# A change to a kernel

A Trainium2 kernel in raw Bass. Each change is traced through the code before it is run; then its result is given, and at the end why.

## The inputs

The reference program's inputs, by name, type and shape:

~~~text
x: float32 [8, 256, 128]
ctx_1024: float32 [8, 64, 128]
mask_1x1xSxS2_fk1: float32 [1, 1, 256, 64]
mask_BxSxS2_bk1: bool [8, 256, 64]
L0_xattn_wq: float32 [128, 128]
L0_xattn_bq: float32 [128]
L0_xattn_wk: float32 [128, 128]
L0_xattn_bk: float32 [128]
L0_xattn_wv: float32 [128, 128]
L0_xattn_bv: float32 [128]
L0_xattn_wo: float32 [128, 128]
L0_xattn_bo: float32 [128]
L0_ffn_n1_w: float32 [128]
L0_ffn_n2_w: float32 [128]
L0_ffn_wq: float32 [128, 128]
L0_ffn_wk: float32 [128, 128]
L0_ffn_wv: float32 [128, 128]
L0_ffn_wo: float32 [128, 128]
L0_ffn_qn_w: float32 [8]
L0_ffn_kn_w: float32 [8]
L0_ffn_gate_w: float32 [4, 128]
L0_ffn_e0_up: float32 [256, 128]
L0_ffn_e0_down: float32 [128, 256]
L0_ffn_e1_w1: float32 [256, 128]
L0_ffn_e1_w2: float32 [256, 128]
L0_ffn_e1_down: float32 [128, 256]
L0_ffn_e2_l1: float32 [256, 128]
L0_ffn_e2_l2: float32 [256, 256]
L0_ffn_e2_l3: float32 [256, 256]
L0_ffn_e2_l4: float32 [128, 256]
L0_ffn_e3_down: float32 [128, 128]
L0_ffn_e3_up: float32 [256, 128]
L0_ffn_e3_out: float32 [128, 256]
L1_xattn_wq: float32 [16, 128, 64]
L1_xattn_bq: float32 [16, 64]
L1_xattn_wk: float32 [16, 128, 64]
L1_xattn_bk: float32 [16, 64]
L1_xattn_wv: float32 [16, 128, 64]
L1_xattn_bv: float32 [16, 64]
L1_xattn_wo: float32 [1024, 128]
L1_xattn_bo: float32 [128]
L1_ffn_gate_w: float32 [128, 8]
L1_ffn_w1: float32 [8, 128, 512]
L1_ffn_w3: float32 [8, 128, 512]
L1_ffn_w2: float32 [8, 512, 128]
L2_xattn_Wq: float32 [128, 128]
L2_xattn_bq: float32 [128]
L2_xattn_Wk: float32 [128, 128]
L2_xattn_bk: float32 [128]
L2_xattn_Wv: float32 [128, 128]
L2_xattn_bv: float32 [128]
L2_xattn_Wo: float32 [128, 128]
L2_xattn_bo: float32 [128]
L2_ffn_Wg: float32 [8, 128]
L2_ffn_W1: float32 [8, 256, 128]
L2_ffn_W2: float32 [8, 256, 128]
L2_ffn_W3: float32 [8, 128, 256]
L3_xattn_w_cq: float32 [128]
L3_xattn_b_cq: float32 []
L3_xattn_w_c: float32 [128]
L3_xattn_b_c: float32 []
L3_xattn_w_q: float32 [128]
L3_xattn_b_q: float32 []
L3_xattn_W_l: float32 [128, 512]
L3_xattn_b_l: float32 [128]
L3_ffn_gate_w: float32 [64, 128]
L3_ffn_gate_bias: float32 [64]
L3_ffn_eg_w: float32 [64, 64, 128]
L3_ffn_eu_w: float32 [64, 64, 128]
L3_ffn_ed_w: float32 [64, 128, 64]
L3_ffn_sg_w: float32 [128, 128]
L3_ffn_su_w: float32 [128, 128]
L3_ffn_sd_w: float32 [128, 128]
~~~

## The kernel

This version passes the check below. Parts that the changes do not touch are left out, as marked.

~~~python
from contextlib import ExitStack
import concourse.bass as bass
from concourse import mybir
F32 = mybir.dt.float32
F32R = mybir.dt.float32r
BF16 = mybir.dt.bfloat16
U8 = mybir.dt.uint8
ALU = mybir.AluOpType
ACT = mybir.ActivationFunctionType
X = mybir.AxisListType.X
P = 128
B, S, D = 8, 256, 128
KEYS = 64
TILES = B * S // P
TPB = S // P
HEADS = 16
HD = D // HEADS
GROUP = 4
GROUPS = TILES // GROUP
BIG = 1.0e30
EPS_LN, EPS_RMS = 1.0e-5, 1.1920929e-07
KEEP = 32
def wait(eng, sem, value):
    if not isinstance(value, int) or value > 0:
        eng.wait_ge(sem, value)
def ds(i, n):
    return bass.ds(i * n, n)
# ... lines 28 to 30 left out
    def sb(self, name, shape, dt=F32):
        return self.stack.enter_context(self.nc.sbuf_tensor(self.tag + name, shape, dt))
    def ps(self, name, cols=512):
        return self.stack.enter_context(self.nc.psum_tensor(self.tag + name, [P, cols], F32))
    def sem(self, name):
        handle = self.stack.enter_context(self.nc.semaphore(self.tag + name))
        if self.tag:
            SPENT.append(handle.num)
        return handle
# ... lines 40 to 52 left out
def normalise(nc, tag, src, ident, root, out_T, center=True, second=None, out_natural=None, channel_scale=1.0,
# ... lines 54 to 56 left out
    with ExitStack() as stack:
# ... lines 58 to 65 left out
        ps_t = [m.ps(f"ps_t{i}") for i in range(2)]
        E = gate_w.shape[1] if gate_w is not None else 0
# ... lines 68 to 198 left out
HG = 4
ROWS = 3 * HG * HD
SUBSETS = HEADS // HG
PAIR = TPB * P
NA = 8 * HD + 8
def keep_busy(nc, bank, ones, times):
    for _ in range(times):
# ... lines 206 to 226 left out
        for row, part in ((0, 0), (32, 0 if out is self.q else 1), (64, 1 if out is self.q else 0)):
# ... lines 228 to 234 left out
def open_small(nc, tag, x, ident, root, zT, w, st, ctx2T, groupmask, takes, loads=None, arrived=None, ident_loaded=None,
               first=None):
# ... lines 237 to 244 left out
        ps_t = [m.ps(f"ps_t{i}") for i in range(2)]
# ... lines 246 to 254 left out
        cols = lambda g: slice(g * 512, (g + 1) * 512)
# ... lines 256 to 447 left out
def attend_small(nc, tag, x, w, st, ident, ident_r, groupmask, scale, ones_b, mask=None, loads=None):
    RING = 3
# ... lines 450 to 452 left out
        mx = [m.sb(f"mx{i}", [P, TPB, HEADS]) for i in range(2)]
# ... lines 454 to 457 left out
        ps_s = [m.ps(f"ps_s{i}") for i in range(2)]
        ps_t = [m.ps(f"ps_t{i}") for i in range(RING)]
        ps_o = m.ps("ps_o")
# ... lines 461 to 467 left out
        cols = lambda b: slice(b * PAIR, (b + 1) * PAIR)
# ... lines 469 to 536 left out
            def project(n):
                pe.wait_ge(onT_ready, n + 1)
                nc.tensor.matmul(ps_w[:, 0:P], onT[n % 2][:, :], w["wo"][:, :], start=True, stop=True)\
                    .then_inc(w_done, 1)
# ... lines 541 to 643 left out
            def add(n):
                dve.wait_ge(w_done, n + 1)
                dve.wait_ge(bias_added, n + 1)
                nc.vector.tensor_tensor(x[:, n, :], x[:, n, :], ps_w[:, 0:P], ALU.add).then_inc(x_done, 1)
# ... lines 648 to 686 left out
def attend_wide(nc, tag, x, w, zT, kT_all, vT_all, ident, neg, ident_b, loads=None):
    scale = 0.125
    with ExitStack() as stack:
# ... lines 690 to 695 left out
        mx = [m.sb(f"mx{i}", [P, HEADS]) for i in range(2)]
        den = [m.sb(f"den{i}", [P, HEADS]) for i in range(2)]
        pT = [m.sb(f"pT{i}", [P, 8, P]) for i in range(2)]
        ps_q = m.ps("ps_q", 1024)
        ps_s = m.ps("ps_s", 1024)
        ps_t = m.ps("ps_t", 1024)
        ps_v = m.ps("ps_v", 512)
        ps_o = m.ps("ps_o", 512)
# ... lines 704 to 809 left out
        def _(dve):
            def step(t, r, b):
# ... lines 812 to 833 left out
                if live(t, 4):
                    dve.wait_ge(o_done, t - 3)
                    dve.wait_ge(bias_added, t - 3)
                    row = x[:, bass.ds(t - 4, 1), :].rearrange("p a b -> p (a b)")
                    nc.vector.tensor_tensor(row, row, ps_o[:, 0:D], ALU.add).then_inc(x_done, 1)
            rotate(dve, step)
def project_self(nc, tag, w, zT, ident, q_all, k_all, v_all, eps_tile):
    HALF = TILES // 2
    with ExitStack() as stack:
# ... lines 843 to 848 left out
        ps_t = {n: [m.ps(f"ps_{n}{i}") for i in range(2)] for n in "qk"}
# ... lines 850 to 854 left out
        flat = lambda half: ms[:, half.start:half.stop, :].rearrange("p a b -> p (a b)")
# ... lines 856 to 858 left out
        def _(pe):
            def project(t):
                if t >= 2:
                    pe.wait_ge(ms_ready, t - 1)
                nc.tensor.matmul(ps_p[t % 2][:, 0:3 * D], zT[:, t * P:(t + 1) * P], w["wqkv"][:, :],
                                 start=True, stop=True).then_inc(p_done, 1)
# ... lines 865 to 882 left out
        def _(act):
# ... lines 884 to 893 left out
            def high(t):
# ... lines 895 to 923 left out
        def _(dve):
# ... lines 925 to 932 left out
            def low(t):
                dve.wait_ge(high_ready, t + 1)
                for n in "qk":
                    r = low_rows[n]
                    part = out_of[n][r, t, :, :].rearrange("p g c -> p (g c)")
# ... lines 938 to 949 left out
def attend_self(nc, tag, x2, w, q_all, k_all, v_all, ident, groupmask, causal, ident_b):
    scale = float(HD) ** -0.5
    NA = 8 * HD + 8
    CH = 12
    with ExitStack() as stack:
        m = Memory(nc, stack, tag)
        qs = [m.sb(f"qs{i}", [ROWS, HEADS // HG, P], F32R) for i in range(2)]
        keys = m.sb("keys", [ROWS, TPB, HEADS // HG, P])
# ... lines 958 to 960 left out
        mx = [m.sb(f"mx{i}", [P, 4]) for i in range(2)]
# ... lines 962 to 965 left out
        ps_s = [m.ps(f"ps_s{i}") for i in range(2)]
        ps_t = [m.ps(f"ps_t{i}") for i in range(2)]
        ps_o = [m.ps(f"ps_o{i}") for i in range(2)]
# ... lines 969 to 1019 left out
        def _(pool):
            def fill(b):
# ... lines 1022 to 1030 left out
                for kb in range(2):
                    out = vaug[kb][:, :, :].rearrange("p a (h c) -> p (a h) c", c=NA + HD)[:, :, 0:HD]
                    src = v_all[:, bass.ds(b * 2 + kb, 1), :].rearrange("p a (h d) -> p (a h) d", d=HD)
# ... lines 1034 to 1039 left out
        def _(pe):
            def step(n, r, b):
                if alive(n, 0):
# ... lines 1043 to 1050 left out
                    if r < 4:
                        keys = kbd[:, 4 * r:4 * r + 4, 0:P]
                        out3 = out[:, :].rearrange("p (h k) -> p h k", k=P)
                        diag, heads = out3, 4
                    else:
                        keys = kbd[:, 2 * (r - 4):2 * (r - 4) + 2, :]
# ... lines 1057 to 1094 left out
        def _(act):
            def step(n, r, b):
                if alive(n, 2):
                    act.wait_ge(t_done, n - 1)
                    wait(act, pv_done, n - 3)
                    nc.scalar.activation(pT[r % 2][:, :, :].rearrange("p a b -> p (a b)"), ps_t[r % 2][:, :],
                                         ACT.Copy).then_inc(pT_ready, 1)
                if alive(n, 0):
                    act.wait_ge(sub_done, n + 1)
                    nc.scalar.activation(sm[r % 3][:, :], sm[r % 3][:, :], ACT.Exp, scale=scale).then_inc(p_ready, 1)
                if found := finishing(TURN, r, b):
# ... lines 1106 to 1108 left out
                    nc.scalar.activation(onT[:, :], ps_w[:, 0:P], ACT.Copy).then_inc(onT_ready, 1)
            rotate_chunks(act, step, 8)
        @block.vector
        def _(dve):
# ... lines 1113 to 1115 left out
            for kb in range(2):
                ones = vaug[kb][:, :, 0:8 * (NA + 1)].rearrange("p a (h c) -> p a h c", c=NA + 1)
# ... lines 1118 to 1123 left out
            def step(n, r, b):
                if alive(n, 0):
                    heads = 4 if r < 4 else 2
                    dve.wait_ge(s_done, n + 1)
# ... lines 1128 to 1131 left out
                    nc.vector.tensor_tensor(sm[r % 3][:, :].rearrange("p (h k) -> p h k", h=heads), s3,
                                            mx[r % 2][:, 0:heads].unsqueeze(2).broadcast_to([P, heads, 512 // heads]),
                                            ALU.subtract).then_inc(sub_done, 1)
                if found := finishing(NORMALISE, r, b):
# ... lines 1136 to 1140 left out
                    dve.drain()
                    nc.vector.tensor_tensor(on[:, :].rearrange("p (a h d) -> p a h d", a=2, d=HD),
                                            halves[:, :, 0:8 * HD].rearrange("p a (h d) -> p a h d", d=HD),
                                            rden[:, :, :].unsqueeze(3).broadcast_to([P, 2, 8, HD]), ALU.mult)\
                        .then_inc(on_ready, 1)
                if found := finishing(ADD, r, b):
                    par, tile = found
                    dve.wait_ge(w_done, tile + 1)
# ... lines 1149 to 1309 stand in the diff
    rest, key = m.sb("g_rest", sh), m.sb("g_key", sh)
    mx, s1, s2 = m.sb("g_mx", [P, TILES]), m.sb("g_s1", [P, TILES]), m.sb("g_s2", [P, TILES])
    wide = lambda t: t[:, :].unsqueeze(2).broadcast_to(sh)
    ranks = rank[:, 0:E].unsqueeze(1).broadcast_to(sh)
    def first_of_max(values, out):
        nc.vector.tensor_reduce(mx[:, :], values, X, ALU.max)
        dve.drain()
        nc.vector.tensor_tensor(key[:, :, :], values, wide(mx), ALU.is_equal)
# ... lines 1318 to 1325 left out
    nc.vector.tensor_tensor(e[:, :, :], L[:, :, :], wide(mx), ALU.subtract).then_inc(dve_sem, 1)
# ... lines 1327 to 1346 left out
    last = nc.vector.tensor_tensor(G[:, :, :], sel[:, :, :], wide(s2), ALU.mult)
# ... lines 1348 to 1350 left out
class StreamedExperts:
    NAMES = ("w1", "w3", "w2")
    def __init__(self, nc, m, zero, E, NF, w1, w3, w2):
        self.nc, self.zero, self.E, self.NF, self.src = nc, zero, E, NF, (w1, w3, w2)
        slots = lambda n, dt: [m.sb(f"{n}_{i}", [P, NF * P], dt) for i in range(2)]
        self.raw = {n: slots(n, F32) for n in self.NAMES}
        self.high = {n: slots(n + "h", F32R) for n in self.NAMES}
        self.low = {n: slots(n + "l", F32R) for n in self.NAMES}
        self.loaded = [m.sem(f"w_loaded{i}") for i in range(2)]
        self.low_made = m.sem("low_made")
    def load(self, sp, p, e):
        for name, src in zip(self.NAMES, self.src):
            sp.dma_start(self.raw[name][e][:, :], src[bass.ds(p * 2 + e, 1)].rearrange("a p n -> p (a n)"))\
                .then_inc(self.loaded[e], 16)
    def split_step(self, pool, e, i):
        name = self.NAMES[i % 3]
        raw, high, low = (w[name][e][:, :] for w in (self.raw, self.high, self.low))
# ... lines 1368 to 1372 left out
        last = self.nc.gpsimd.tensor_tensor(low, raw, high, ALU.subtract)
# ... lines 1374 to 1387 left out
def experts_gated(nc, tag, x, z, L, rank, weights, ident, gates_dram, room, then_load=None):
    E, NF = weights.E, weights.NF
    U = 2 * GROUPS * NF
    K = 2 * GROUPS
    RING = 4
# ... lines 1393 to 1402 left out
    with ExitStack() as stack:
# ... lines 1404 to 1413 left out
        ps_a = [m.ps(f"ps_a{i}") for i in range(2)]
        ps_b = [m.ps(f"ps_b{i}") for i in range(2)]
        ps_y = [m.ps(f"ps_y{i}") for i in range(2)]
        ps_t = [m.ps(f"ps_t{i}") for i in range(2)]
# ... lines 1418 to 1431 left out
        def _(sp):
            def fetch_gate(p, k):
                src = gates_dram[bass.ds(p * 2 + k // GROUPS, 1), k % GROUPS * 512:(k % GROUPS + 1) * 512]
# ... lines 1435 to 1456 left out
            def add(p, k):
                pool.wait_ge(scale_done, p * K + k + 1)
                cols = slice(k % GROUPS * 512, (k % GROUPS + 1) * 512)
                nc.gpsimd.tensor_tensor(room[:, cols], room[:, cols], scaled[k % 2][:, :], ALU.add).then_inc(summed, 1)
# ... lines 1461 to 1533 left out
        def _(act):
# ... lines 1535 to 1544 left out
            def high(p, u):
# ... lines 1546 to 1598 left out
BATCH = 3
# ... lines 1600 to 1603 left out
class SortedWeights:
    RAW = 4
    def __init__(self, nc, m, NF, w1, w3, w2):
        self.nc, self.NF, self.src = nc, NF, (w1, w3, w2)
        self.F = NF * P
        self.span = 2 * self.F
        self.raw = [m.sb(f"raw{i}", [P, 3 * self.F]) for i in range(self.RAW)]
        self.high, self.low, self.down = (m.sb(n, [P, SORT_E * self.span], F32R) for n in ("high", "low", "down"))
        self.loaded = [m.sem(f"loaded{i}") for i in range(self.RAW)]
        self.high_made, self.low_made = m.sem("high_made"), m.sem("low_made")
    def load(self, sp, e):
        for i, src in enumerate(self.src):
# ... lines 1616 to 1624 left out
    def views(self, e):
        raw = self.raw[e % self.RAW]
        cols = slice(e * self.span, (e + 1) * self.span)
# ... lines 1628 to 1630 left out
    def make_high(self, act, e):
        up, down, high, _, down_high, _ = self.views(e)
        act.wait_ge(self.loaded[e % self.RAW], 48 * (e // self.RAW + 1))
        self.nc.scalar.activation(high, up, ACT.Copy)
        self.nc.scalar.activation(down_high, down, ACT.Copy).then_inc(self.high_made, 1)
    def make_low(self, dve, e):
        up, down, high, low, down_high, down_low = self.views(e)
        dve.wait_ge(self.high_made, e + 1)
        self.nc.vector.tensor_tensor(low, up, high, ALU.subtract)
        self.nc.vector.tensor_tensor(down_low, down, down_high, ALU.subtract).then_inc(self.low_made, 1)
def experts_sorted(nc, tag, x, L, rank, sort, weights, ident, rows, drams, prefilled, signals, then_load=None):
    NF, F = weights.NF, weights.F
    E = SORT_E
    CELLS = TILES * E
# ... lines 1645 to 1647 left out
    with ExitStack() as stack:
        m = Memory(nc, stack, tag)
        sh = [P, TILES, E]
        first, second, rest, key, place = (m.sb(n, sh) for n in ("first", "second", "rest", "key", "place"))
        chosen = m.sb("chosen", sh, BF16)
        mx1, mx2, top, share1, share2 = (m.sb(n, [P, TILES]) for n in ("mx1", "mx2", "top", "share1", "share2"))
# ... lines 1654 to 1667 left out
        part = [m.sb(f"part{i}", [P, D]) for i in range(2)]
# ... lines 1669 to 1683 left out
        ps_r, ps_c = ps_z[:, 0:CELLS], ps_y[:, 0:CELLS]
# ... lines 1685 to 1696 left out
        def _(sp):
# ... lines 1698 to 1707 left out
            for g in range(GROUPS):
                for k in range(PICKS):
                    first_row = k * B * S + g * GROUP * P
                    src = y_dram[first_row:first_row + GROUP * P, :].rearrange("(t p) d -> p t d", p=P)
# ... lines 1712 to 1743 left out
        def _(pe):
            pe.wait_ge(chosen_ready, 1)
            cells = chosen[:, :, :].rearrange("p t e -> p (t e)")
            nc.tensor.matmul(ps_c, sort["ones"], cells, start=True, stop=True)
            nc.tensor.matmul(ps_r, sort["upper"], cells, start=True, stop=False, skip_group_check=True)
            for t in range(1, TILES):
                last = nc.tensor.matmul(ps_r[:, t * E:], sort["ones"], cells[:, 0:CELLS - t * E], start=False,
                                        stop=t == TILES - 1, skip_group_check=True)
# ... lines 1752 to 1779 left out
            def down(j, off):
# ... lines 1781 to 1783 left out
                for f in range(NF):
                    hh, hl = (t[j % 2][:, f * P:(f + 1) * P] for t in (h_high, h_low))
                    both, one = (weights.down[:, bass.ds(off + f * 2 * D, n)] for n in (2 * D, D))
# ... lines 1787 to 1841 left out
        def _(dve):
            wide = lambda t: t[:, :].unsqueeze(2).broadcast_to(sh)
# ... lines 1844 to 1937 left out
def experts_mixed(nc, tag, x, x2, w, zT, L, rank):
    HID = ("a0", "a1", "u0", "u1", "b0", "b1", "g0", "v0", "g1", "v1", "c0", "c1", "d0", "p0", "p1")
    ORDER = HID[:13] + ("y0", "p0", "p1", "y1", "y2", "y3")
    ACT_OPS = ("a0", "a1", "u0", "u1", "b0", "b1", "g0", "g1", "c0", "c1", "d0", "p0", "p1")
    NB = 5
# ... lines 1943 to 1946 left out
    with ExitStack() as stack:
# ... lines 1948 to 1957 left out
        bank = {n: ps_h[i % NB] for i, n in enumerate(HID)}
# ... lines 1959 to 2001 left out
        def _(act):
            act.wait_ge(logits_shifted, 1)
            e_flat = gate_exp[:, :, :].rearrange("p a b -> p (a b)")
            nc.scalar.activation(e_flat, e_flat, ACT.Exp).then_inc(gates_exp, 1)
# ... lines 2006 to 2013 left out
        def _(dve):
            top2_gates(nc, m, dve, gates_exp, logits_shifted, L, gate_exp, G, 4, rank, 1.0e-8)
            def group(g):
# ... lines 2017 to 2025 left out
                for e in range(4):
                    dve.wait_ge(down_done, g * 4 + e + 1)
                    for j in range(GROUP):
                        row = x2[:, bass.ds(g * GROUP + j, 1), KEEP:D].rearrange("p a b -> p (a b)")
                        last = nc.vector.scalar_tensor_tensor(
                            out=row, in0=ps_y[e % 2][:, j * D + KEEP:(j + 1) * D],
                            scalar=G[:, bass.ds(g * GROUP + j, 1), e], in1=row, op0=ALU.mult, op1=ALU.add)
                    last.then_inc(added, 1)
                    dve.drain()
            first_then_others(dve, group)
            nc.vector.tensor_tensor(x[:, :, :], x[:, :, :], x2[:, :, :], ALU.add)
class ManyExperts:
    PIECES = 4
# ... lines 2039 to 2067 stand in the diff
    BLOCKS = (E * W) // P + 1
    SHARED = BLOCKS - 1
    PAIRS = E // 2
    SLOTS = 4
    SENTINEL = 3.0e38
    turned_gates = room[0:E, :]
    with ExitStack() as stack:
        m = Memory(nc, stack, tag)
        s = [m.sb(f"s{i}", [P, 512]) for i in range(3)]
        h = [m.sb(f"h{i}", [P, 512]) for i in range(3)]
        h_parts = [[m.sb(f"h_{part}{i}", [P, 512], F32R) for part in ("high", "low")] for i in range(3)]
        y = m.sb("y", [P, 512])
        gate = [m.sb(f"gate{i}", [P, 512]) for i in range(SLOTS)]
# ... lines 2081 to 2087 stand in the diff
        ps_b = [m.ps(f"ps_b{i}") for i in range(3)]
        ps_g = m.ps("ps_g")
        ps_y = m.ps("ps_y")
        gate_loaded = [m.sem(f"gate_loaded{i}") for i in range(SLOTS)]
        gates_stored = [m.sem(f"gates_stored{g}") for g in range(GROUPS)]
        (scores_ready, gates_ready, gates_turned, gates_out, a_done, b_done, s_ready, h_ready, g_ready, high_ready,
         low_ready, down_done, y_out, y_turned, added) = (m.sem(n) for n in (
             "scores_ready", "gates_ready", "gates_turned", "gates_out", "a_done", "b_done", "s_ready", "h_ready",
# ... lines 2096 to 2114 left out
        def _(sp):
            def fetch(g, pair):
                for e in range(2):
                    src = gates_dram[2 * pair + e:2 * pair + e + 1, ds(g, 512)].partition_broadcast(W)
                    sp.dma_start(gate[pair % SLOTS][e * W:(e + 1) * W, :], src).then_inc(gate_loaded[pair % SLOTS], 16)
            def group(g):
                for pair in range(PAIRS):
                    if pair >= SLOTS or not isinstance(g, int):
                        sp.wait_ge(g_ready, g * PAIRS + pair - SLOTS + 1)
# ... lines 2124 to 2131 left out
        def _(pe):
# ... lines 2133 to 2140 left out
            def step(n, c, g):
                if alive(n, 0):
# ... lines 2143 to 2146 left out
                    for bank, w, done in ((ps_a, weights.gate, a_done), (ps_b, weights.up, b_done)):
                        three_passes(nc, bank[c % 3][:, :], [part[:, cols] for part in w], rhs).then_inc(done, 1)
# ... lines 2149 to 2165 left out
        def _(act):
# ... lines 2167 to 2185 left out
            def high(n, c, g, lag):
# ... lines 2187 to 2206 left out
        def _(dve):
            flat = lambda a: a.rearrange("p a b -> p (a b)")
# ... lines 2209 to 2244 left out
            def step(n, c, g):
                if alive(n, 0):
                    dve.wait_ge(s_ready, n + 1)
                    dve.wait_ge(b_done, n + 1)
# ... lines 2249 to 2251 left out
                if alive(n, 1):
                    k, _ = of(c, g, 1)
                    dve.wait_ge(high_ready, n)
                    nc.vector.tensor_tensor(h_parts[k % 3][1][:, :], h[k % 3][:, :], h_parts[k % 3][0][:, :],
                                            ALU.subtract).then_inc(low_ready, 1)
# ... lines 2257 to 2264 left out
def arrive(nc, sem, value):
    with nc.Block() as block:
        @block.sync
        def _(sp):
            sp.wait_ge(sem, value)
def build(nc, A, out):
    with ExitStack() as top:
        m = Memory(nc, top)
        x = m.sb("x", [P, TILES, D])
        zT = m.sb("zT", [P, TILES * P])
        ident = m.sb("ident", [P, P])
# ... lines 2276 to 2278 left out
        until = m.sb("until", [P, SORT_E, SORT_E])
        starts = m.sb("starts", [1, BLOCKS])
        blank = m.sb("blank", [P, ROW])
        prefilled = m.sem("prefilled")
        groupmask = m.sb("groupmask", [ROWS, HG])
        ones = m.sb("ones", [1, P])
        zero = m.sb("zero", [P, 1])
# ... lines 2286 to 2292 stand in the diff
        two_way = {n: m.sb("L3" + n, sh) for n, sh in (
            ("w_cq", [P, 1]), ("w_c", [P, 1]), ("w_q", [P, 1]), ("b_cq", [P, 1]), ("b_c", [P, 1]), ("b_q", [P, 1]),
            ("wl", [P, 4, D]), ("b_l", [P, D]))}
        gate1, gate2 = m.sb("gate1", [P, 8]), m.sb("gate2", [P, 8])
        gate3 = m.sb("gate3", [P, 64])
        bias3 = m.sb("bias3", [P, 64])
        x_loaded = [m.sem(f"x_loaded{g}") for g in range(GROUPS)]
        ident_loaded, soonest_loaded, first_loaded, soon_loaded, later_loaded = (m.sem(n) for n in (
            "ident_loaded", "soonest_loaded", "first_loaded", "soon_loaded", "later_loaded"))
        stored = m.sem("stored")
        sorted_dram = [nc.dram_tensor(f"sorted{i}", (BLOCKS * P, ROW), F32).ap() for i in range(1)]
        y_dram = [nc.dram_tensor(f"sorted_y{i}", (PICKS * B * S, D), F32).ap() for i in range(1)]
        drams = list(zip(sorted_dram, y_dram))
        signals = [(m.sem(f"scattered{i}"), [m.sem(f"y_stored{i}_{r}") for r in range(4)]) for i in range(1)]
# ... lines 2307 to 2309 left out
        gates_dram = nc.dram_tensor("gates_by_expert", (64, B * S), F32).ap()
# ... lines 2311 to 2343 left out
        ctx_rows = mf.sb("ctx_rows", [P, B * KEYS // P, D])
        whole = lambda tile: tile[tuple(slice(None) for _ in tile.shape)]
        soonest = [(ctx_rows, A["ctx"].rearrange("(t p) d -> p t d", p=P)), (small0["wk"], A["L0wk"]),
                   (small0["bk"], A["L0bk"]), (small0["wq"], A["L0wq"]), (small0["bq"], A["L0bq"])]
        first = [(t, A["L0" + k]) for k, t in small0.items() if k in ("wv", "bv")]
        first += [(takes, A["takes"]), (eye2, A["eye2"]), (mask0, A["mask0"].rearrange("(t p) k -> p t k", p=P)),
                  (groupmask, A["groupmask"]), (causal, A["causal"]), (upper, A["upper"]),
# ... lines 2351 to 2357 stand in the diff
        later += [(gate2, A["gate2"]), (gate3, A["gate3"]), (bias3, A["bias3"])]
        with nc.Block() as block:
            @block.sync
            def _(sp):
                for g in range(GROUPS):
                    tiles = slice(g * GROUP, (g + 1) * GROUP)
                    sp.dma_start(x[:, tiles, :], A["x"].rearrange("(t p) d -> p t d", p=P)[:, tiles, :])\
                        .then_inc(x_loaded[g], 16)
                    if g == 0:
                        sp.dma_start(ident[:, :], A["ident"]).then_inc(ident_loaded, 16)
            @block.scalar
            def _(act):
                for tile, src in soonest:
                    act.dma_start(tile[tuple(slice(None) for _ in tile.shape)], src).then_inc(soonest_loaded, 16)
# ... lines 2372 to 2381 left out
        def load(tiles, loaded, blanks=()):
            def program(sp):
                for tile, src in tiles:
                    sp.dma_start(whole(tile), src).then_inc(loaded, 16)
                for dram in blanks:
                    sp.dma_start(dram.rearrange("(b p) c -> p b c", p=P),
                                 blank[:, :].unsqueeze(1).broadcast_to([P, BLOCKS, ROW])).then_inc(prefilled, 16)
            return program
        idn = ident[:, :]
# ... lines 2391 to 2440 left out
        with ExitStack() as stack:
            mw = Memory(nc, stack, "w1_")
            weights = SortedWeights(nc, mw, 4, A["L1w1"], A["L1w3"], A["L1w2"])
# ... lines 2444 to 2455 left out
        many = ManyExperts(nc, m, 66 * 64, A["L3eg"], A["L3eu"], A["L3ed"])
        with ExitStack() as stack:
            mw = Memory(nc, stack, "w2_")
            weights = StreamedExperts(nc, mw, zero[:, 0:1], 8, 2, A["L2w1"], A["L2w3"], A["L2w2"])
            z = [mw.sb(n, [P, TILES * P], F32R) for n in ("z_high", "z_low")]
            normalise(nc, "n7_", x, idn, root_ln, zT, gate_w=gate2, logits=logits[8], then=ACT.Exp, parts=z,
                      loads=weights.first_loads, meanwhile=weights.first_splits)
            experts_gated(nc, "e2_", x, z, logits[8], rank, weights, idn, gates_dram, zT,
                          lambda sp: many.load_piece(sp, 0))
# ... lines 2465 to 2471 stand in the diff
        experts_many(nc, "e3_", x, z, logits[64], bias3[:, :], many, idn,
                     gates_dram, zT)
        finish()
def lay_out(i):
    import numpy as np
    c = lambda a: np.ascontiguousarray(a)
    rows = lambda v: c(np.broadcast_to(v.reshape(1, -1), (P, v.size)))
# ... lines 2479 to 2541 left out
~~~

## The check

Each version is built for the chip and then run in the instruction-level simulator with its race detector on. The run must end, and the outputs must be finite and agree with the reference within bounds. A version can fail by a data race, a semaphore race, a deadlock, NaN or inf, wrong values, a read of memory that it has not written, or a refusal by the build. The simulator fills memory that was never written with NaN and refuses most reads of bytes that still belong to an earlier tile.

## Change 1, to the kernel above

~~~diff
--- before.py
+++ after.py
@@ -1149,161 +1149,205 @@
                     row = x2[:, bass.ds(tile, 1), KEEP:D].rearrange("p a b -> p (a b)")
                     nc.vector.tensor_tensor(row, row, ps_w[:, P + KEEP:2 * P], ALU.add).then_inc(x_done, 1)
             rotate_chunks(dve, step, 8)
-def attend_two_way(nc, tag, x, w, zT, ctxT, ctx_nat, ident, ones, many):
+def attend_two_way(nc, tag, x, w, zT, ctxT, ctx2, ident, many):
+    PAIRS = B // 2
+    W = 2 * S
     with ExitStack() as stack:
         m = Memory(nc, stack, tag)
-        R = m.sb("R", [P, B * KEYS + KEYS])
-        qrow = m.sb("qrow", [P, B * KEYS])
+        many.second_room(m)
+        R = m.sb("R", [P, B * KEYS])
         wq_bc = m.sb("wq_bc", [P, P])
         const = m.sb("const", [P, 1])
-        NS = 4
-        seqs = range(NS)
-        a = [m.sb(f"a{i}", [P, TPB, KEYS]) for i in seqs]
-        mx = [m.sb(f"mx{i}", [P, TPB]) for i in seqs]
-        rs = [m.sb(f"rs{i}", [P, TPB]) for i in seqs]
-        aT = [m.sb(f"aT{i}", [KEYS, S]) for i in seqs]
-        row = [m.sb(f"row{i}", [1, S]) for i in seqs]
-        one = [m.sb(f"one{i}", [1, 2]) for i in seqs]
-        c2q = [m.sb(f"c2q{i}", [P, S]) for i in seqs]
-        prod = [m.sb(f"prod{i}", [P, S]) for i in seqs]
-        tmp = [m.sb(f"tmp{i}", [P, S]) for i in seqs]
-        q2c = [m.sb(f"q2c{i}", [P, 1]) for i in seqs]
-        w14 = [m.sb(f"w14{i}", [P, D]) for i in seqs]
-        ps_s = [m.ps(f"ps_s{i}") for i in seqs]
-        ps_a = [m.ps(f"ps_a{i}") for i in seqs]
-        ps_c, ps_q = ps_a, ps_s[NS - 1]
-        (wq_ready, qrow_done, set_up, s_done, sub_done, exp_done, a_ready, a_turned, aT_ready,
-         row_sub, row_exp, row_ready, c_done, c2q_ready, ready, o_done, x_done, bias_added) = (m.sem(n) for n in (
-             "wq_ready", "qrow_done", "set_up", "s_done", "sub_done", "exp_done", "a_ready",
-             "a_turned", "aT_ready", "row_sub", "row_exp", "row_ready", "c_done", "c2q_ready", "ready",
-             "o_done", "x_done", "bias_added"))
+        pick = m.sb("pick", [B, B, P])
+        a = m.sb("a", [P, TILES, KEYS])
+        mx, mxc, rs = (m.sb(n, [P, TILES]) for n in ("mx", "mxc", "rs"))
+        aT = m.sb("aT", [P, B * P])
+        row = m.sb("row", [B, S])
+        top, total = m.sb("top", [B, 1]), m.sb("total", [B, 1])
+        tmp = m.sb("tmp", [P, W])
+        q2c = m.sb("q2c", [P, 2])
+        w14 = [m.sb(f"w14{i}", [P, 2, D]) for i in range(2)]
+        prod = [m.sb(f"prod{i}", [P, W]) for i in range(2)]
+        c2q = [m.sb(f"c2q{i}", [P, W]) for i in range(2)]
+        ps_s = [m.ps(f"ps_s{i}") for i in range(2)]
+        ps_t = [m.ps(f"ps_t{i}") for i in range(2)]
+        ps_x, ps_b, ps_c, ps_o = (m.ps(n) for n in ("ps_x", "ps_b", "ps_c", "ps_o"))
+        spread_in, turned_in, out_in = (ps_b, ps_s[0]), ((ps_c, ps_s[1]), (ps_x, ps_t[1])), (ps_o, ps_t[0])
+        (wq_ready, set_up, pick_ready, s_done, mx_ready, sub_done, exp_done, a_ready, a_turned, aT_ready, mx_turned,
+         row_sub, row_exp, row_ready, b_done, w14_ready, c_done, c2q_ready, prod_ready, o_done, x_done, bias_added) = (
+             m.sem(n) for n in (
+                 "wq_ready", "set_up", "pick_ready", "s_done", "mx_ready", "sub_done", "exp_done", "a_ready", "a_turned",
+                 "aT_ready", "mx_turned", "row_sub", "row_exp", "row_ready", "b_done", "w14_ready", "c_done",
+                 "c2q_ready", "prod_ready", "o_done", "x_done", "bias_added"))
         block = stack.enter_context(nc.Block())
+        half_tiles = lambda h: slice(h * TILES // 2, (h + 1) * TILES // 2)
+        pair_cols = lambda p: slice(p * W, (p + 1) * W)
+        by_tile = lambda cols, j: cols.rearrange("p (i j c) -> p i j c", j=TPB, c=P)[:, :, j, :]
+        one_tile = lambda bank: bank[:, 0:2 * P].rearrange("p (i c) -> p i c", c=P)
         block.sync(many.loads)
         @block.gpsimd
         def _(pool):
-            for i in range(B // NS):
-                for t in range(i * NS * TPB, (i + 1) * NS * TPB):
-                    last = nc.gpsimd.tensor_tensor(x[:, t, :], x[:, t, :], w["b_l"][:, :], ALU.add)
-                last.then_inc(bias_added, 1)
-                for piece in (2 * i, 2 * i + 1):
-                    many.make_low(pool, piece)
+            many.make_low(pool, 0)
+            for t in range(TILES):
+                nc.gpsimd.tensor_tensor(x[:, t, :], x[:, t, :], w["b_l"][:, :], ALU.add).then_inc(bias_added, 1)
+            for piece in range(1, many.PIECES):
+                many.make_low(pool, piece)
         @block.tensor
         def _(pe):
             pe.wait_ge(wq_ready, 1)
-            nc.tensor.matmul(ps_q[:, :], wq_bc[:, :], ctxT[:, :], start=True, stop=True).then_inc(qrow_done, 1)
+            for h in range(2):
+                keys = ctxT[:, h * B * KEYS // 2:(h + 1) * B * KEYS // 2].rearrange("p (b k) -> p b k", k=KEYS)
+                nc.tensor.matmul(ps_s[h][:, :].rearrange("p (b j k) -> p b j k", j=TPB, k=KEYS), wq_bc[:, :],
+                                 keys.unsqueeze(2).broadcast_to([P, B // 2, TPB, KEYS]), start=True, stop=False,
+                                 skip_group_check=True)
             pe.wait_ge(set_up, 1)
-            for i in range(B // NS):
-                for r in seqs:
-                    wait(pe, x_done, (i - 1) * NS + r + 1)
+            for h in range(2):
+                for i in range(TILES // 2):
+                    t = h * TILES // 2 + i
+                    b = t // TPB
+                    last = nc.tensor.matmul(ps_s[h][:, i * KEYS:(i + 1) * KEYS], zT[:, t * P:(t + 1) * P],
+                                            R[:, b * KEYS:(b + 1) * KEYS], start=False, stop=True, skip_group_check=True)
+                last.then_inc(s_done, 1)
+            pe.wait_ge(mx_ready, 2)
+            for j in range(TPB):
+                last = nc.tensor.transpose(ps_x[0:B, j * P:(j + 1) * P],
+                                           mxc[:, :].rearrange("p (b j) -> p j b", j=TPB)[:, j, :], ident)
+            last.then_inc(mx_turned, 1)
+            for h in range(2):
+                pe.wait_ge(a_ready, h + 1)
+                for i in range(B // 2):
+                    b = h * B // 2 + i
+                    last = nc.tensor.transpose(ps_t[h][:, i * P:(i + 1) * P],
+                                               a[:, TPB * b:TPB * b + TPB, :].rearrange("p j k -> p (j k)"), ident)
+                last.then_inc(a_turned, 1)
+            def spread_rows(p):
+                wait(pe, w14_ready, p - 1)
+                for i in range(2):
+                    last = nc.tensor.matmul(spread_in[p % 2][:, i * S:(i + 1) * S], pick[:, 2 * p + i, :], row[:, :],
+                                            start=True, stop=True)
+                last.then_inc(b_done, 1)
+            def mix_keys(p):
+                pe.wait_ge(aT_ready, 1 if p == 0 else 2)
+                wait(pe, c2q_ready, p - 1)
+                wait(pe, prod_ready, p - 1)
+                for i in range(2):
+                    b = 2 * p + i
                     for j in range(TPB):
-                        last = nc.tensor.matmul(ps_s[r][:, j * P:(j + 1) * P], zT[:, (i * NS + r) * S + j * P:(i * NS + r) * S + (j + 1) * P],
-                                                R[:, bass.ds((i * NS + r) * KEYS, 2 * KEYS)], start=True, stop=True)
-                    last.then_inc(s_done, 1)
-                for r in seqs:
-                    pe.wait_ge(a_ready, i * NS + r + 1)
-                    for j in range(TPB):
-                        nc.tensor.transpose(ps_a[r][0:1, S + j * P:S + (j + 1) * P], mx[r][:, j:j + 1], ident)
-                    for j in range(TPB):
-                        last = nc.tensor.transpose(ps_a[r][0:KEYS, j * P:(j + 1) * P], a[r][:, j, :], ident)
-                    last.then_inc(a_turned, 1)
-                for r in seqs:
-                    pe.wait_ge(aT_ready, i * NS + r + 1)
-                    pe.wait_ge(row_sub, i * NS + r + 1)
-                    nc.tensor.matmul(ps_c[r][:, 0:S], ctx_nat[:, i * NS + r, :], aT[r][:, :], start=True, stop=True)
-                    pe.wait_ge(row_ready, i * NS + r + 1)
-                    nc.tensor.matmul(ps_c[r][:, S:2 * S], ones, row[r][:, :], start=True, stop=True)\
-                        .then_inc(c_done, 1)
-                for r in seqs:
-                    pe.wait_ge(ready, i * NS + r + 1)
-                    for j in range(TPB):
-                        cols = slice(j * P, (j + 1) * P)
-                        out = ps_s[r][:, S + j * P:S + (j + 1) * P]
-                        nc.tensor.matmul(out, zT[:, (i * NS + r) * S + j * P:(i * NS + r) * S + (j + 1) * P], w14[r][:, :], start=True, stop=False)
-                        nc.tensor.matmul(out, c2q[r][:, cols], w["wl"][:, 1, :], start=False, stop=False)
-                        last = nc.tensor.matmul(out, prod[r][:, cols], w["wl"][:, 2, :], start=False, stop=True)
-                    last.then_inc(o_done, 1)
+                        half = slice(j * KEYS, (j + 1) * KEYS)
+                        last = nc.tensor.matmul(turned_in[p % 2][j][:, i * P:(i + 1) * P], ctx2[half, b, :],
+                                                aT[half, b * P:(b + 1) * P], start=True, stop=True)
+                last.then_inc(c_done, 1)
+            def project(p):
+                wait(pe, x_done, p - 1)
+                pe.wait_ge(c2q_ready, p + 1)
+                pe.wait_ge(w14_ready, p + 1)
+                pe.wait_ge(prod_ready, p + 1)
+                for i in range(2 * TPB):
+                    out, cols = out_in[p % 2][:, i * D:(i + 1) * D], slice(i * P, (i + 1) * P)
+                    t = 2 * TPB * p + i
+                    nc.tensor.matmul(out, zT[:, t * P:(t + 1) * P], w14[p % 2][:, i // TPB, :], start=True, stop=False)
+                    nc.tensor.matmul(out, c2q[p % 2][:, cols], w["wl"][:, 1, :], start=False, stop=False)
+                    last = nc.tensor.matmul(out, prod[p % 2][:, cols], w["wl"][:, 2, :], start=False, stop=True)
+                last.then_inc(o_done, 1)
+            pe.wait_ge(pick_ready, 1)
+            pe.wait_ge(row_ready, 1)
+            for p in range(PAIRS + 1):
+                if p < PAIRS:
+                    spread_rows(p)
+                    mix_keys(p)
+                if p > 0:
+                    project(p - 1)
         @block.scalar
         def _(act):
-            for i in range(B // NS):
-                for r in seqs:
-                    act.wait_ge(sub_done, i * NS + r + 1)
-                    flat = a[r][:, :, :].rearrange("p a b -> p (a b)")
-                    nc.scalar.activation(flat, flat, ACT.Exp).then_inc(exp_done, 1)
-                for r in seqs:
-                    act.wait_ge(a_turned, i * NS + r + 1)
-                    nc.scalar.activation(aT[r][:, :], ps_a[r][0:KEYS, 0:S], ACT.Copy).then_inc(aT_ready, 1)
-                    act.wait_ge(row_sub, i * NS + r + 1)
-                    nc.scalar.activation(row[r][:, :], row[r][:, :], ACT.Exp).then_inc(row_exp, 1)
-                many.make_high(act, 2 * i + 1)
-                for r in seqs:
-                    act.wait_ge(c_done, i * NS + r + 1)
-                    nc.scalar.activation(c2q[r][:, :], ps_c[r][:, 0:S], ACT.Copy).then_inc(c2q_ready, 1)
-                if i < B // NS - 1:
-                    many.make_high(act, 2 * i + 2)
+            nc.scalar.activation(pick[:, :, :], ident[0:B, 0:B].unsqueeze(2).broadcast_to([B, B, P]), ACT.Copy)\
+                .then_inc(pick_ready, 1)
+            for h in range(2):
+                act.wait_ge(sub_done, h + 1)
+                flat = a[:, half_tiles(h), :].rearrange("p t k -> p (t k)")
+                nc.scalar.activation(flat, flat, ACT.Exp).then_inc(exp_done, 1)
+            act.wait_ge(row_sub, 1)
+            nc.scalar.activation(row[:, :], row[:, :], ACT.Exp).then_inc(row_exp, 1)
+            for h in range(2):
+                act.wait_ge(a_turned, h + 1)
+                nc.scalar.activation(aT[:, h * B * P // 2:(h + 1) * B * P // 2], ps_t[h][:, :], ACT.Copy)\
+                    .then_inc(aT_ready, 1)
+            def turned_keys(p):
+                act.wait_ge(c_done, p + 1)
+                wait(act, o_done, p - 1)
+                for j in range(TPB):
+                    last = nc.scalar.activation(by_tile(c2q[p % 2][:, :], j), one_tile(turned_in[p % 2][j]), ACT.Copy)
+                last.then_inc(c2q_ready, 1)
+            many.make_high(act, 1)
+            for p in range(PAIRS):
+                turned_keys(p)
+                if p == 1:
+                    many.make_high(act, 2)
+            many.make_high(act, 3)
         @block.vector
         def _(dve):
-            nc.vector.tensor_copy(wq_bc[:, :], w["w_q"][:, 0:1].broadcast_to([P, P]))
-            nc.vector.tensor_tensor(const[:, :], w["b_q"][:, 0:1], w["b_c"][:, 0:1], ALU.add).then_inc(wq_ready, 1)
-            nc.vector.tensor_scalar(R[:, 0:B * KEYS], ctxT[:, :], w["w_cq"][:, 0:1], w["w_c"][:, 0:1],
-                                    ALU.mult, ALU.add)
-            nc.vector.memset(R[:, B * KEYS:], 0.0)
+            nc.vector.tensor_copy(wq_bc[:, :], w["w_q"][:, 0:1].broadcast_to([P, P])).then_inc(wq_ready, 1)
+            nc.vector.tensor_tensor(const[:, :], w["b_q"][:, 0:1], w["b_c"][:, 0:1], ALU.add)
+            nc.vector.tensor_scalar(R[:, :], ctxT[:, :], w["w_cq"][:, 0:1], w["w_c"][:, 0:1], ALU.mult, ALU.add)\
+                .then_inc(set_up, 1)
             dve.drain()
             nc.vector.tensor_tensor(const[:, :], const[:, :], w["b_cq"][:, 0:1], ALU.add)
+            wide = lambda tile, h: tile[:, half_tiles(h)].unsqueeze(2).broadcast_to([P, TILES // 2, KEYS])
+            for h in range(2):
+                dve.wait_ge(s_done, h + 1)
+                scores = ps_s[h][:, :].rearrange("p (t k) -> p t k", k=KEYS)
+                nc.vector.tensor_reduce(mx[:, half_tiles(h)], scores, X, ALU.max)
+                dve.drain()
+                nc.vector.tensor_scalar(mxc[:, half_tiles(h)], mx[:, half_tiles(h)], const[:, 0:1], None, ALU.add)\
+                    .then_inc(mx_ready, 1)
+                dve.drain()
+                nc.vector.scalar_tensor_tensor(out=a[:, half_tiles(h), :], in0=scores, scalar=const[:, 0:1],
+                                               in1=wide(mxc, h), op0=ALU.add, op1=ALU.subtract).then_inc(sub_done, 1)
+            def normalise_keys(h):
+                dve.wait_ge(exp_done, h + 1)
+                nc.vector.reduce_sum(rs[:, half_tiles(h)], a[:, half_tiles(h), :], X)
+                dve.drain()
+                nc.vector.reciprocal(rs[:, half_tiles(h)], rs[:, half_tiles(h)])
+                dve.drain()
+                nc.vector.tensor_tensor(a[:, half_tiles(h), :], a[:, half_tiles(h), :], wide(rs, h), ALU.mult)\
+                    .then_inc(a_ready, 1)
+            dve.wait_ge(mx_turned, 1)
+            nc.vector.tensor_reduce(top[:, :], ps_x[0:B, 0:S], X, ALU.max)
             dve.drain()
-            dve.wait_ge(qrow_done, 1)
-            nc.vector.tensor_scalar(qrow[:, :], ps_q[:, :], const[:, 0:1], None, ALU.add).then_inc(set_up, 1)
+            nc.vector.tensor_scalar(row[:, :], ps_x[0:B, 0:S], top[:, 0:1], None, ALU.subtract).then_inc(row_sub, 1)
+            normalise_keys(0)
+            dve.wait_ge(row_exp, 1)
+            nc.vector.reduce_sum(total[:, :], row[:, :], X)
             dve.drain()
-            for i in range(B // NS):
-                for r in seqs:
-                    dve.wait_ge(s_done, i * NS + r + 1)
-                    nc.vector.tensor_tensor(a[r][:, :, :],
-                                            ps_s[r][:, 0:S].rearrange("p (j k) -> p j k", k=P)[:, :, 0:KEYS],
-                                            qrow[:, ds(i * NS + r, KEYS)].unsqueeze(1).broadcast_to([P, TPB, KEYS]),
-                                            ALU.add)
-                    dve.drain()
-                    nc.vector.tensor_reduce(mx[r][:, :], a[r][:, :, :], X, ALU.max)
-                    dve.drain()
-                    nc.vector.tensor_tensor(a[r][:, :, :], a[r][:, :, :],
-                                            mx[r][:, :].unsqueeze(2).broadcast_to([P, TPB, KEYS]), ALU.subtract)\
-                        .then_inc(sub_done, 1)
-                for r in seqs:
-                    dve.wait_ge(exp_done, i * NS + r + 1)
-                    nc.vector.reduce_sum(rs[r][:, :], a[r][:, :, :], X)
-                    dve.drain()
-                    nc.vector.reciprocal(rs[r][:, :], rs[r][:, :])
-                    dve.drain()
-                    nc.vector.tensor_tensor(a[r][:, :, :], a[r][:, :, :],
-                                            rs[r][:, :].unsqueeze(2).broadcast_to([P, TPB, KEYS]), ALU.mult)\
-                        .then_inc(a_ready, 1)
-                for r in seqs:
-                    dve.wait_ge(aT_ready, i * NS + r + 1)
-                    nc.vector.tensor_reduce(one[r][:, 0:1], ps_a[r][0:1, S:2 * S], X, ALU.max)
-                    dve.drain()
-                    nc.vector.tensor_scalar(row[r][:, :], ps_a[r][0:1, S:2 * S], one[r][:, 0:1], None, ALU.subtract)\
-                        .then_inc(row_sub, 1)
-                for r in seqs:
-                    dve.wait_ge(row_exp, i * NS + r + 1)
-                    nc.vector.reduce_sum(one[r][:, 1:2], row[r][:, :], X)
-                    dve.drain()
-                    nc.vector.reciprocal(one[r][:, 1:2], one[r][:, 1:2])
-                    dve.drain()
-                    nc.vector.tensor_scalar(row[r][:, :], row[r][:, :], one[r][:, 1:2], None, ALU.mult)\
-                        .then_inc(row_ready, 1)
-                for r in seqs:
-                    dve.wait_ge(c2q_ready, i * NS + r + 1)
-                    nc.vector.tensor_tensor(tmp[r][:, :], zT[:, ds(i * NS + r, S)], ps_c[r][:, S:2 * S], ALU.mult)
-                    dve.drain()
-                    nc.vector.reduce_sum(q2c[r][:, :], tmp[r][:, :], X)
-                    dve.drain()
-                    nc.vector.scalar_tensor_tensor(out=w14[r][:, :], in0=w["wl"][:, 3, :], scalar=q2c[r][:, 0:1],
-                                                   in1=w["wl"][:, 0, :], op0=ALU.mult, op1=ALU.add)
-                    nc.vector.tensor_tensor(prod[r][:, :], zT[:, ds(i * NS + r, S)], c2q[r][:, :], ALU.mult).then_inc(ready, 1)
-                dve.wait_ge(bias_added, i + 1)
-                for r in seqs:
-                    dve.wait_ge(o_done, i * NS + r + 1)
-                    xs = x[:, bass.ds((i * NS + r) * TPB, TPB), :]
-                    nc.vector.tensor_tensor(xs, xs, ps_s[r][:, S:2 * S].rearrange("p (j d) -> p j d", d=D), ALU.add)\
-                        .then_inc(x_done, 1)
+            nc.vector.reciprocal(total[:, :], total[:, :])
+            dve.drain()
+            nc.vector.tensor_scalar(row[:, :], row[:, :], total[:, 0:1], None, ALU.mult).then_inc(row_ready, 1)
+            normalise_keys(1)
+            def add(p):
+                dve.wait_ge(o_done, p + 1)
+                dve.wait_ge(bias_added, 2 * TPB * (p + 1))
+                xs = x[:, 2 * TPB * p:2 * TPB * (p + 1), :]
+                nc.vector.tensor_tensor(xs, xs, out_in[p % 2][:, :].rearrange("p (t d) -> p t d", d=D), ALU.add)\
+                    .then_inc(x_done, 1)
+            for p in range(PAIRS):
+                dve.wait_ge(b_done, p + 1)
+                nc.vector.tensor_tensor(tmp[:, :], zT[:, pair_cols(p)], spread_in[p % 2][:, :], ALU.mult)
+                dve.drain()
+                nc.vector.reduce_sum(q2c[:, :], tmp[:, :].rearrange("p (b s) -> p b s", s=S), X)
+                dve.drain()
+                wait(dve, o_done, p - 1)
+                for i in range(2):
+                    last = nc.vector.scalar_tensor_tensor(out=w14[p % 2][:, i, :], in0=w["wl"][:, 3, :],
+                                                          scalar=q2c[:, i:i + 1], in1=w["wl"][:, 0, :],
+                                                          op0=ALU.mult, op1=ALU.add)
+                last.then_inc(w14_ready, 1)
+                dve.wait_ge(c_done, p + 1)
+                for j in range(TPB):
+                    last = nc.vector.tensor_tensor(by_tile(prod[p % 2][:, :], j), by_tile(zT[:, pair_cols(p)], j),
+                                                   one_tile(turned_in[p % 2][j]), ALU.mult)
+                last.then_inc(prod_ready, 1)
+                if p > 0:
+                    add(p - 1)
+            add(PAIRS - 1)
 def top2_gates(nc, m, dve, act_sem, dve_sem, L, e, G, E, rank, eps, done=None):
     sh = [P, TILES, E]
     sel, pick = m.sb("g_sel", sh), m.sb("g_pick", sh)
@@ -2039,29 +2083,36 @@
     def __init__(self, nc, m, cols, eg, eu, ed):
         self.nc, self.src = nc, (eg, eu, ed)
         self.piece = cols // self.PIECES
-        self.raw = [m.sb(n + "_raw", [P, self.piece]) for n in ("eg", "eu", "ed")]
-        self.loaded, self.high_made, self.low_made = (m.sem(n) for n in ("loaded", "high_made", "low_made"))
+        self.raw = [[m.sb(n + "_raw", [P, self.piece]) for n in ("eg", "eu", "ed")]]
+        self.loaded = [m.sem(f"loaded{i}") for i in range(2)]
+        self.high_made, self.low_made = m.sem("high_made"), m.sem("low_made")
     def make_room(self, m):
         self.gate, self.up, self.down = self.parts = [
             [m.sb(n + part, [P, self.piece * self.PIECES], F32R) for part in ("_high", "_low")]
             for n in ("eg", "eu", "ed")]
+    def second_room(self, m):
+        self.raw.append([m.sb(n + "_raw", [P, self.piece]) for n in ("eg", "eu", "ed")])
     def load_piece(self, sp, i):
-        for raw, src in zip(self.raw, self.src):
-            sp.dma_start(raw[:, :], src[:, bass.ds(i * self.piece, self.piece)]).then_inc(self.loaded, 16)
+        for raw, src in zip(self.raw[i % 2], self.src):
+            sp.dma_start(raw[:, :], src[:, bass.ds(i * self.piece, self.piece)]).then_inc(self.loaded[i % 2], 16)
     def loads(self, sp):
-        for i in range(1, self.PIECES):
-            sp.wait_ge(self.low_made, i)
+        self.load_piece(sp, 1)
+        for i in range(2, self.PIECES):
+            sp.wait_ge(self.low_made, i - 1)
             self.load_piece(sp, i)
     def make_high(self, act, i):
-        act.wait_ge(self.loaded, i * 48 + 48)
-        for raw, (high, _) in zip(self.raw, self.parts):
+        act.wait_ge(self.loaded[i % 2], 48 * (i // 2 + 1))
+        for raw, (high, _) in zip(self.raw[i % 2], self.parts):
             last = self.nc.scalar.activation(high[:, bass.ds(i * self.piece, self.piece)], raw[:, :], ACT.Copy)
         last.then_inc(self.high_made, 1)
     def make_low(self, pool, i):
         pool.wait_ge(self.high_made, i + 1)
-        for raw, (high, low) in zip(self.raw, self.parts):
-            cols = bass.ds(i * self.piece, self.piece)
-            last = self.nc.gpsimd.tensor_tensor(low[:, cols], raw[:, :], high[:, cols], ALU.subtract)
+        part = self.piece // 3
+        for raw, (high, low) in zip(self.raw[i % 2], self.parts):
+            for k in range(3):
+                cols = bass.ds(i * self.piece + k * part, part)
+                last = self.nc.gpsimd.tensor_tensor(low[:, cols], raw[:, k * part:(k + 1) * part], high[:, cols],
+                                                    ALU.subtract)
         last.then_inc(self.low_made, 1)
 def experts_many(nc, tag, x, z, L, bias, weights, ident, gates_dram, room):
     E, W, GRP = 64, 64, 8
@@ -2081,7 +2132,7 @@
         G = m.sb("G", [P, TILES, E])
         grp = m.sb("grp", [P, TILES, 12])
         grp_rest = m.sb("grp_rest", [P, TILES, 12])
-        cand, rest = (raw[:, 0:TILES * (E + 2)].rearrange("p (t e) -> p t e", e=E + 2) for raw in weights.raw[0:2])
+        cand, rest = (raw[:, 0:TILES * (E + 2)].rearrange("p (t e) -> p t e", e=E + 2) for raw in weights.raw[0][0:2])
         top = m.sb("top", [P, TILES, 8])
         den = m.sb("den", [P, TILES])
         ps_a = [m.ps(f"ps_a{i}") for i in range(3)]
@@ -2286,7 +2337,7 @@
         eps = m.sb("eps", [P, 3])
         logits = {E: m.sb(f"logits{E}", [P, TILES, E]) for E in (4, 8)}
         ctxT = m.sb("ctxT", [P, B * KEYS])
-        ctx_nat = m.sb("ctx_nat", [KEYS, B, D])
+        ctx_nat = m.sb("ctx_nat", [P, B, D])
         small2 = {n: m.sb("L2" + n, sh) for n, sh in (
             ("wq", [P, D]), ("wk", [P, D]), ("wv", [P, D]), ("wo", [P, D]), ("bq", [P, 1]), ("bk", [P, 1]),
             ("bv", [P, D]), ("bo", [P, D]))}
@@ -2351,7 +2402,7 @@
                   (mask1, A["mask1"].rearrange("(t p) k -> p t k", p=P)), (small0["wo"], A["L0wo"]),
                   (small0["bo"], A["L0bo"])]
         soon = [(rank, A["rank"]), (until, A["until"].rearrange("p (a b) -> p a b", b=SORT_E)), (starts, A["starts"]),
-                (ctx_nat, A["ctx"].rearrange("(b k) d -> k b d", k=KEYS))]
+                *((ctx_nat[half * KEYS:(half + 1) * KEYS, :, :], A["ctx"].rearrange("(b k) d -> k b d", k=KEYS)) for half in range(2))]
         soon += [(t, A["L0f" + k]) for k, t in self_w.items()] + [(t, A["L1" + k]) for k, t in wide1.items()]
         soon += [(gate1, A["gate1"])]
         later = [(t, A["L2" + k]) for k, t in small2.items()] + [(t, A["L3" + k]) for k, t in two_way.items()]
@@ -2465,7 +2516,7 @@
         clear_spent(nc)
         many.make_room(m)
         normalise(nc, "n8_", x, idn, root_ln, zT, then=ACT.Exp, before=lambda act: many.make_high(act, 0))
-        attend_two_way(nc, "t3_", x, two_way, zT, ctxT, ctx_nat, idn, ones[:, :], many)
+        attend_two_way(nc, "t3_", x, two_way, zT, ctxT, ctx_nat, idn, many)
         z = [m.sb(n, [P, TILES * P], F32R) for n in ("z_high", "z_low")]
         logits[64] = m.sb("logits64", [P, TILES, 64])
         normalise(nc, "n9_", x, idn, root_ln, zT, gate_w=gate3, logits=logits[64], then=ACT.Sigmoid, parts=z)
~~~

### Trace

1. Hunks in order.
 - `attend_two_way` is rewritten. It works on pairs of sequences (`PAIRS = 4`, `W = 512`) and has new tiles `pick`, `a`, `mxc`, `row`, `q2c` and others. Eight one-bank PSUM tensors are declared: `ps_s` x2, `ps_t` x2, `ps_x`, `ps_b`, `ps_c`, `ps_o`. There are 22 semaphores, and Pool, PE, ACT and DVE have new programs.
 - `ManyExperts` gets two `raw` slots, `loaded` per slot, `second_room`, and a `make_low` cut in thirds.
 - `experts_many` takes `cand, rest` from `weights.raw[0][0:2]`.
 - `ctx_nat` becomes `[P, B, D]` and is filled by two DMAs in `soon`. The call loses `ones`.

2. PSUM and SBUF space. The banks are 2+2+4 = 8 of 2 KiB, which exactly fills the eight. The new SBUF tiles come to about 28 KiB plus 3*1056*4 = 12672 B for `second_room`, against about 29 KiB before. The later `experts_many` phase holds `z` (16 KiB), `logits64` (4 KiB), `s`, `h`, `h_parts`, `y`, `gate` (34 KiB) and `G` while the same expert parts are live, which is more than this phase's 41 KiB. Growth here should not set the peak.

3. `ctx_nat`: who writes partitions 64..127? The list comprehension gives halves 0 and 1, `ctx_nat[half * KEYS:(half + 1) * KEYS, :, :]`, both `[64, 8, 128]`, matching the source view. `whole(tile)` slices an access pattern instead of a tensor; slicing a pattern is ordinary use. The line that waits on `soon_loaded` is left out.

4. Scores. The first matmul per h writes all 512 columns with `start=True`; its moving operand is `[P,4,2,64]` with a zero step over j. Then 8 matmuls of 64 columns with `start=False` add `zT.T @ R`. Could a bit be clear? The PSUM page of the Trainium skill says a `first_mm` matmul sets the bits of the columns it writes, so all 512 accumulate. Tile t=5 uses b=2 and `R[:,128:192]`; t=15 uses b=7 and ends at 512. `set_up` comes from the `R` write, `wq_ready` from the `wq_bc` copy. The old padded `R` tail has no reader left.

5. DVE chain. `const` is written, `R` follows, then `dve.drain()`, then the second `const` add. Its next reader is `mxc = mx + const`, after the drain that follows the reduce. `a = (scores + const) - mxc` also has a drain before it. It reads one PSUM input and one SBUF input, which is legal.

6. Row softmax. PE waits `mx_ready` 2, then transposes `mxc` columns `b*2+j` for j=0,1 into `ps_x[0:8, j*128:]`, so row b holds s = j*128+p. DVE waits `mx_turned`, reduces, drains and subtracts, giving `row_sub`. ACT exponentiates to `row_exp`; DVE sums, drains, takes the reciprocal, drains and scales to `row_ready`. All partitions are 0..7. `pick[k,b,:] = ident[k,b]`, so `pick[:,b,:].T @ row` spreads row b over 128 partitions. PE waits `pick_ready` and `row_ready`.

7. Key weights. `a[:, 2b:2b+2, :]` is 128 contiguous columns; its transpose puts j*64+k on partitions. `aT` half h holds b = 4h..4h+3. `mix_keys(0)` waits `aT_ready` 1 and reads b=0,1; p=1 reads b=2,3, and p=2,3 read half 1 under a count of 2. The K=64 matmuls at partitions 0 and 64 are different row tiles. The Trainium skill forbids two row tiles writing one bank at the same time. j=0 goes to `ps_c` or `ps_x`, j=1 to `ps_s[1]` or `ps_t[1]`: separate banks.

8. First reuse of early banks. `ps_s[1]` at p=0: its last DVE reader increments `sub_done` 2; exp 2 follows, then `a_ready` 2, for which PE has waited. `ps_s[0]` at p=1 closes by the same chain. `ps_x` at p=1: read before `row_sub`, and PE passed `row_ready`. `ps_t[1]` at p=1 waits `aT_ready` 2. `ps_t[0]` is written by `project(1)`, after that wait.

9. Steady reuse, p=2. `spread_rows(2)` waits `w14_ready` 1, after the read of `ps_b` for p=0. `mix_keys(2)` waits `c2q_ready` 1 and `prod_ready` 1, both readers. `project(2)` waits `x_done` 1 for `ps_o`. `c2q`, `w14` and `prod` of parity 0 are rewritten after `o_done` 1. For p=3 the counts are all 2. The lags match two slots.

10. Two readers of one bank. ACT's `turned_keys(p)` and DVE's `prod` both read `turned_in[p%2][j]` after `c_done` p+1, and no wait orders them. The old code had DVE wait `c2q_ready` before it read `ps_c`. Is this a conflict? Both are reads, so no bytes race. The Trainium skill (PSUM) does say ScalarE and VectorE reads at the same time on one bank and quadrant raise a collision on hardware. For p=0, PE issues `spread_rows` and `mix_keys` back to back, while DVE must do `tmp`, two drains, a reduce and two `w14` writes after `b_done`; ACT's two 256-column copies are likely finished first. Nothing enforces that, and whether the detector counts two unordered reads is not shown. This stays open as the main risk.

11. Deadlock. PE runs spread 0, mix 0, spread 1, mix 1, project 0, spread 2, mix 2, project 1, and so on. DVE at p=1 waits `b_done` 2 and `c_done` 2, then `add(0)` needs `o_done` 1, which needs `c2q`, `w14` and `prod` at 1: all earlier. DVE p=2 needs `o_done` 1, already given. At p=3 `add(2)` needs project 2, which PE issues after mix 3; mix 3 needs only counts of 2. `project(3)` waits `x_done` 2. `add(3)` is last. No cycle.

12. Piece loading. `load_piece(0)` went to `loaded[0]` and n8's `make_high(0)` waits 48. SP loads piece 1 at once, piece 2 after `low_made` 1, piece 3 after `low_made` 2. `make_high(2)` waits `loaded[0]` 96, `make_high(3)` waits `loaded[1]` 96. Could one slot's DMAs mix? Piece 2 starts only after `make_low(0)`, hence after 48 was reached; piece 3 likewise. Pool does `make_low(0)` first, and ACT's `make_high(1)` needs only piece 1. The pieces close without a cycle.

13. `make_low` thirds: 1056/3 = 352, exact. The increment sits on the last chunk. Each Pool core takes its share in order, and completion needs all eight, so `raw` is free by then. `cand` needs 16*66 = 1056 columns, all of `raw[0][i]`, which lives in the outer memory. The slot 1 tiles die with this phase, after `make_low(3)`.

14. Output. `by_tile` puts sequence i, tile j at column i*256+j*128, which is `cols` for index 2i+j; `w14[..., i // TPB, :]` picks the sequence. Each group of three matmuls closes before the next `start=True`, so clearing the bank's bits loses nothing. `add(p)` waits `bias_added` 4(p+1), one increment per tile; p=3 waits 16. Shapes are `[P,4,128]` on both sides.

15. Weighing. Values, counts, shapes and space all close. The riskiest access is the unordered pair of reads in step 10. Against writers it is closed by `wait(pe, c2q_ready, p - 1)` with `wait(pe, prod_ready, p - 1)`; between the two reads nothing closes it. Since both only read and probably fall at different times, the forecast is a pass, with a PSUM bank conflict as the main alternative.

Verdict before the run: it passes the check (chance of passing: 64 in 100).

### Result

The version failed with a data race.

~~~text
PsumBankConflict: PSUM bank conflict (core 0): DVE READ(t3_ps_c) and the earlier Activation READ(t3_ps_c) both use PSUM bank 6, partitions 0-31, and nothing orders them: the earlier instruction is Activation instruction #948 and engine DVE is only synchronized with Activation instructions through #943.
Prior Instruction I-12257 : ACT Activation wait:S[t3_c_done]>=1 out=[dt.float32@t3_c2q0_set:[[512, 128], [256, 2], [1, 128]]] in=[dt.float32@t3_ps_c_set:[[512, 128], [1, 256]], 0, 1, 0] func=ActivationFunctionType.Copy 
Current Instruction I-12327 : DVE TensorTensor wait:S[t3_c_done]>=1 out=[dt.float32@t3_prod0_set:[[512, 128], [256, 2], [1, 128]]] in=[dt.float32@zT_set:[[2048, 128], [256, 2], [1, 128]], dt.float32@t3_ps_c_set:[[512, 128], [1, 256]]] op=AluOpType.mult 
~~~

## Trying a fix

Step 10 found it: ACT #948, the copy in `turned_keys(0)`, and DVE's `prod` multiply both read `t3_ps_c` (bank 6) after `c_done` 1, while DVE is synchronized only through #943. A DVE wait on `c2q_ready` p+1 orders both banks of every pair.

~~~diff
--- before.py
+++ after.py
@@ -1342,4 +1342,5 @@
                 last.then_inc(w14_ready, 1)
                 dve.wait_ge(c_done, p + 1)
+                dve.wait_ge(c2q_ready, p + 1)
                 for j in range(TPB):
                     last = nc.vector.tensor_tensor(by_tile(prod[p % 2][:, :], j), by_tile(zT[:, pair_cols(p)], j),
~~~

`c2q_ready` p+1 rises after both ACT copies, so each DVE multiply follows the copy on its bank. ACT needs only `c_done` p+1, `o_done` p-1 and pieces that wait on nothing from DVE's later work, so no cycle appears; at p=3, `o_done` 2 comes from `project(1)`, already fed. No space or total changes. The other banks have a single reader or a PE write between readers. A fault hidden later in the run remains the main risk. Chance of passing: 88 in 100.

The patched version passed the check.

The run confirms that `dve.wait_ge(c2q_ready, p + 1)` cures the fault and that the check finds no second one; the patched version was not run on a chip. The wait covers both banks, so it gives up DVE's multiply on j=0 beside ACT's copy on j=1. It also puts DVE's multiplies behind `make_high(1)` at p=0 and behind `make_high(2)` at p=2.

## Why change 1 failed

The rule is the one that step 10 took from the PSUM page: two engines on one bank and quadrant at once collide, reads against reads included. The checker asks for a real order between the two and does not need them to overlap in time. Before the change, DVE's wait on `c2q_ready` came ahead of its read of `ps_c`. Results on a chip could be wrong; whether the reads overlap there was not tried on a chip.

The trace in hindsight. Step 10 found the exact pair, then left it open: "whether the detector counts two unordered reads is not shown". Step 15 turned that into a pass because the reads "probably fall at different times". The likely timing orders nothing, and the stated check includes a race detector. The estimate in step 10 also left out `many.make_high(act, 1)`, which ACT runs before its first copy of these banks. Step 10 saw that the old code had a wait here and did not let that decide; the patched version puts such a wait back.

Step 9's "The lags match two slots" holds for PE against each reader, but says nothing of reader against reader. Step 2's "41 KiB" for this phase is a slip: its own terms, about 28 KiB and 12672 B, make about 40 KiB; it decided nothing.

To carry over. When a rewrite lets ScalarE and VectorE both read the same quadrant of one PSUM bank after the same matmul, look for a wait, or a chain of waits, that puts one read after the other; a shared wait on the producer does not order them, and a bank conflict needs no write.
